# A change to a kernel

A Trainium2 kernel in raw Bass. Each change is traced through the code before it is run; then its result is given, and at the end why.

## The inputs

From the reference program:

~~~python
kernel_name = 'mk_decoder_postln_d1_seqx_r8_066f24'
~~~

The reference program's inputs, by name, type and shape:

~~~text
x: float32 [4, 256, 256]
ctx_512: float32 [4, 256, 64]
L0_attn_w_qkv: float32 [768, 256]
L0_attn_b_qkv: float32 [768]
L0_attn_w_out: float32 [256, 256]
L0_attn_b_out: float32 [256]
L0_xattn_W0: float32 [8, 64, 32]
L0_xattn_a_self0: float32 [8, 32]
L0_xattn_a_neigh0: float32 [8, 32]
L0_xattn_b0: float32 [8, 32]
L0_xattn_W1: float32 [8, 256, 32]
L0_xattn_a_self1: float32 [8, 32]
L0_xattn_a_neigh1: float32 [8, 32]
L0_xattn_b1: float32 [8, 32]
L0_ffn_gate_w: float32 [16, 256]
L0_ffn_expert_gate_w: float32 [16, 176, 256]
L0_ffn_expert_up_w: float32 [16, 176, 256]
L0_ffn_expert_down_w: float32 [16, 256, 176]
L0_ffn_shared_gate_w: float32 [704, 256]
L0_ffn_shared_up_w: float32 [704, 256]
L0_ffn_shared_down_w: float32 [256, 704]
L0_ffn_shared_expert_gate_w: float32 [1, 256]
~~~

## The kernel

This version passes the check below. Parts that the changes do not touch are left out, as marked.

~~~python
import concourse.bass as bass
from concourse import mybir
from contextlib import ExitStack
B, T, D = 4, 256, 256
P = 128
NT = T // P
KD = D // P
NH, DH = 16, 16
SLOT = 64
VS = 32
CF, GH, GO = 64, 8, 32
PTS, ALS, ATS = 8, 5, 8
NE, FE, FS, TOPK = 16, 176, 704, 4
NG = NE + 1
NGP = NG + 1
NF = -(-(NE * FE + FS) // P)
NTT = B * NT
CHUNK = 512
NCH = B * T // CHUNK
EPS = 1e-5
NEG = -1e30
MASK_SCALE = 1e10
CAUSAL = P + T
SMX = 3 * DH + 2
BLOCKS = ((0, 0), (1, 0), (0, 1), (1, 1), (2, 0), (3, 0), (2, 1), (3, 1))
UNITS = 8 * len(BLOCKS)
SLOTS = UNITS + 12
PROJECT_AT = {5: (2, 0), 6: (2, 1), 7: (2, 2), 15: (3, 0), 16: (3, 1), 17: (3, 2)}
ROTATE_AT = {7: (2, 0), 8: (2, 1), 18: (3, 0), 19: (3, 1)}
TURN_AT = {9: 2, 26: 3}
SCORES_AT = {0: (1, 2, 5), 1: (1, 5, 8), 10: (2, 0, 1), 11: (2, 1, 2), 12: (2, 2, 3), 13: (2, 3, 4), 14: (2, 4, 6),
             15: (2, 6, 8), 27: (3, 0, 2), 28: (3, 2, 3), 29: (3, 3, 4), 30: (3, 4, 6), 31: (3, 6, 8)}
MAXIMA_AT = {2: 1, 16: 2, 32: 3}
EXPS_AT = {3: (1, 0, 2), 4: (1, 2, 4), 5: (1, 4, 6), 6: (1, 6, 8), 17: (2, 0, 1), 18: (2, 1, 2), 19: (2, 2, 3),
           20: (2, 3, 4), 21: (2, 4, 6), 22: (2, 6, 8), 33: (3, 0, 2), 34: (3, 2, 3), 35: (3, 3, 4), 36: (3, 4, 6),
           37: (3, 6, 8)}
VALUES_AT = {4: (1, 0, 1), 5: (1, 1, 2), 6: (1, 2, 3), 7: (1, 3, 4), 19: (2, 0, 1), 21: (2, 1, 2), 22: (2, 2, 3),
             23: (2, 3, 4), 34: (3, 0, 1), 36: (3, 1, 2), 37: (3, 2, 3), 38: (3, 3, 4)}
SUMS_AT = {5: (1, 0), 7: (1, 1), 21: (2, 0), 23: (2, 1), 36: (3, 0), 38: (3, 1)}
HEADS_AT = {7: 1, 24: 2, 38: 3}
OUT_AT = {7: 1, 25: 2, 39: 3}
NORM_AT = {7: 1, 26: 2, 39: 3}
XB_AT = {3: 1, 20: 2, 34: 3}
PREPARE_AT = {24: 4, 32: 5}
SPLIT_AT = {49: 0, 53: 1, 57: 2}
TURN_LOGITS_AT = {40: 0, 71: 1}
CENTER_AT = {41: 0, 71: 1}
GATE_EXP_AT = {41: 0, 71: 1}
BEST_AT = {45: 0, 72: 1}
GATES_AT = {46: 0, 73: 1}
TURN_GATES_AT = {48: 0, 74: 1}
def score_bank(i, u):
    if i == 0:
        return u % 2 * 4
    return 6 if i == 1 and u in (0, 2, 4) else 0
def turn_bank(i, n):
    return (0, 1, 4, 5)[n % 4] if i == 0 else n % 2 + (6 if i == 1 else 0)
def project_bank(i, piece):
    return piece if i == 0 else (6, 7, 6)[piece] if i == 1 else 3
AHEAD = 14
FFN_AT = UNITS - 1
LOADS = [(j, (0,)) for j in range(AHEAD)]
for j in range(AHEAD, NF):
    LOADS += [(j, (0, 1))] + ([(j - AHEAD, (1,))] if j < NF - 2 else [])
LOADS += [(AHEAD - 2, (1,)), (AHEAD - 1, (1,))]
FFN = [(w, j, c) for w, (j, cs) in enumerate(LOADS) for c in cs]
LAST = {w: n for n, (w, j, c) in enumerate(FFN)}
WSL, GSL = 3, 4
OUT_STEP = max(n for n, step in enumerate(FFN) if step[2] == 0) + 2
def ffn_bank(n):
    return 6 if n >= 3 and n % 2 else 4
def bank_free(n):
    return n if n < 3 else 0 if n == 3 else n - 1
def experts(j):
    e = min(j * P // FE, NE)
    return e, P if e == NE else min(P, (e + 1) * FE - j * P)
def gate_loads(n):
    return sum(1 if experts(FFN[k][1])[1] == P else 2 for k in range(n % GSL, n + 1, GSL))
class Steps:
    def __init__(self, eng, sem):
        self.eng, self.sem, self.n = eng, sem, 0
    def mark(self, ins):
        ins.then_inc(self.sem, 1)
        self.n += 1
    def wait(self):
        self.eng.wait_ge(self.sem, self.n)
    def link(self, ins):
        self.mark(ins)
        self.wait()
def decoder_layer(nc, xT, x, ctxT, wqkvT, bqkv, woT, bo, W0f, W0r, A0, b0, W1f, W1r, A1, b1,
                  gwT, ffnW, rope_cs, causal_q, causal_k, ident, head_sel, node_onehot, gate_sel,
                  scan_reset, out):
    f32, bf16, f32r = mybir.dt.float32, mybir.dt.bfloat16, mybir.dt.float32r
    ALU = mybir.AluOpType
    ACT = mybir.ActivationFunctionType
    AX = mybir.AxisListType
    ctx = ExitStack()
    with ctx:
        def sb(name, shape, dt=f32):
            return ctx.enter_context(nc.sbuf_tensor(name, shape, dt))
        def sem(name):
            return ctx.enter_context(nc.semaphore(name))
        PS = ctx.enter_context(nc.psum_tensor("PS", [P, 8, 512], f32))
# ... lines 104 to 139 left out
        rstd = sb("rstd", [P, NT])
        mhalf = sb("mhalf", [P, NTT])
        idle_p = sb("idle_p", [P, 1])
        w0r_sb = sb("w0r_sb", [P, KD, CF])
        a0_sb = sb("a0_sb", [P, KD, 2 * GH])
        a1_sb = sb("a1_sb", [P, KD, 2 * GH])
        WC = D + 2 * GH
# ... lines 147 to 186 left out
        gates = nc.dram_tensor("gates", [NG, B * T], f32, kind="Internal").ap()
        WJ = 4 * P + D
        wraw = pT[:, :, :].rearrange("p h q -> p (h q)")[:, 0:WSL * WJ].rearrange("p (s w) -> p s w", s=WSL)
        stats3 = sb("stats3", [P, NTT, 6])
        mv3 = sb("mv3", [P, NTT, 2])
        ve3 = sb("ve3", [P, NTT])
        rstd3 = sb("rstd3", [P, NTT])
        stage_n = x2[0:2 * GH, 0:GH * P // D, :].rearrange("p a c -> p (a c)").rearrange("p (h c) -> p h c", c=P)
        ctx_sb = mk[0:CF, :, :, :].rearrange("p b t c -> p (b t c)").rearrange("p (b n) -> p b n", n=T)
# ... lines 196 to 199 left out
        def keys_turned(i, half):
            if i % 2 == 0:
                return k3T[:, 4 * half:4 * half + 4, :].rearrange("p (k c) n -> p k c n", c=2)
            over = (x2T_hi, x2T_lo)[half]
            return over[:, :, 2 * T:4 * T].rearrange("p k (c n) -> p k c n", n=T)
        def routed(half):
            return PS[:, 2, 0:NTT // 2 * NGP].rearrange("p (t g) -> p t g", g=NGP)
        cb = onehot[:, :, :].bitcast(f32).rearrange("p (s a) t -> p s (a t)", s=GSL)
        whi = q3T[:, :, :, :].rearrange("p i a b -> p (i a b)")[:, 0:WSL * WJ].rearrange("p (s w) -> p s w", s=WSL)
        wlo_a = k3T[:, :, :].rearrange("p a b -> p (a b)")[:, 0:2 * WJ].rearrange("p (s w) -> p s w", s=2)
        wlo_b = q3T[:, :, :, :].rearrange("p i a b -> p (i a b)")[:, WSL * WJ:(WSL + 1) * WJ]
        def wlo(slot, cols):
            return wlo_a[:, slot, cols] if slot < 2 else wlo_b[:, cols]
# ... lines 213 to 215 left out
        names = """tables_loaded consts_loaded wqkv_loaded att_w_loaded gat_w_loaded router_w_loaded xT_loaded xres_loaded ctx_loaded
# ... lines 217 to 223 left out
            cb_loaded3 w_loaded0 w_loaded1 w_loaded2 w_split wd_split pool_step g_ready u_ready silu_done u_used c_used hid_rounded hid_ready
            down_done var3_ready rstd3_ready out_ready out_stored dve_step""".split()
        S = {n: sem(n) for n in names}
        block = ctx.enter_context(nc.Block())
        def unit(n):
            b = n // 8
            g, layer = BLOCKS[b]
            return b, g, layer, n % 8 // 2, n % 2
        @block.sync
        def _(sp):
            def load_x(i, after):
                sp.wait_ge(S["proj_ps"], after)
                sp.dma_start(xT_sb[:], xT[i]).then_inc(S["xT_loaded"], 16)
            def load_residual(i):
                sp.wait_ge(S["y_used"], i)
                sp.dma_start(xres[:], x[i]).then_inc(S["xres_loaded"], 16)
            def place_maxima(i):
                sp.wait_ge(S["negmT_ready"], i + 1)
                for odd in range(2):
                    for part in range(2):
                        row, first = SLOT * odd + 3 * DH + part, (2 * odd + part) * (NH // 2)
                        sp.dma_start(q3T[row:row + 1, i % 2, :, :].bitcast(f32),
                                     negmT[first:first + NH // 2, :].bitcast(f32)).then_inc(S["negT_loaded"], 16)
            def load_hidden(w):
                if w >= WSL:
                    sp.wait_ge(S["wd_split"], w - WSL + 1)
                sp.dma_start(wraw[:, w % WSL, :], ffnW[LOADS[w][0]]).then_inc(S[f"w_loaded{w % WSL}"], 16)
            def store_gates(half):
                sp.wait_ge(S["combT_ready"], half + 1)
                cols = slice(half * CHUNK, (half + 1) * CHUNK)
                sp.dma_start(gates[:, cols], combT[:, cols]).then_inc(S["gates_stored"], 16)
                sp.wait_ge(S["gates_stored"], 16 * (half + 1))
            def load_gates(n):
                w, j, c = FFN[n]
                if n >= GSL:
                    sp.wait_ge(S["c_used"], n - GSL + 1)
                cols = slice(c * CHUNK, (c + 1) * CHUNK)
                e, first = experts(j)
                done = S[f"cb_loaded{n % GSL}"]
                sp.dma_start(cb[0:first, n % GSL, :], gates[e:e + 1, cols].partition_broadcast(first)).then_inc(done, 16)
                if first < P:
                    sp.dma_start(cb[first:P, n % GSL, :],
                                 gates[e + 1:e + 2, cols].partition_broadcast(P - first)).then_inc(done, 16)
            sp.dma_start(xT_sb[:], xT[0]).then_inc(S["xT_loaded"], 16)
            for dst, src in ((rope_sb[:], rope_cs), (identf[:], ident), (maskq[:], causal_q)):
                sp.dma_start(dst, src).then_inc(S["tables_loaded"], 16)
            for dst, src in ((stage_n, node_onehot), (reset_sb[:], scan_reset)):
                sp.dma_start(dst, src).then_inc(S["consts_loaded"], 16)
            for b in range(B):
                sp.dma_start(ctx_sb[:, b, :], ctxT[b]).then_inc(S["ctx_loaded"], 16)
            sp.dma_start(xres[:], x[0]).then_inc(S["xres_loaded"], 16)
            for dst, src in ((w1r_sb[:], W1r), (a1_sb[:], A1), (w1c[:, :, 0:D], W1f)):
                sp.dma_start(dst, src).then_inc(S["gat_w_loaded"], 16)
            load_x(1, 3)
            place_maxima(0)
            load_x(2, 6)
            load_residual(1)
            place_maxima(1)
            load_residual(2)
            load_x(3, 9)
            place_maxima(2)
            load_residual(3)
            place_maxima(3)
            sp.wait_ge(S["pv_done"], 4 * B)
            for w in range(WSL):
                load_hidden(w)
            store_gates(0)
            sp.wait_ge(S["z_ready"], UNITS)
            for n in range(GSL):
                load_gates(n)
            for n in range(GSL, len(FFN)):
                w = FFN[n - GSL][0]
                if LAST[w] == n - GSL and w + WSL < len(LOADS):
                    load_hidden(w + WSL)
                if n == AHEAD + 1:
                    store_gates(1)
                load_gates(n)
            for t in range(NTT):
                sp.wait_ge(S["out_ready"], t + 1)
                sp.dma_start(out[t], y3[:, t, :]).then_inc(S["out_stored"], 16)
            sp.wait_ge(S["out_stored"], 16 * NTT)
        @block.gpsimd
        def _(pool):
            def padding(a):
                return a[:, :, :].bitcast(f32).rearrange("p t (h s) -> p t h s", s=SLOT)
            pool.memset(mhalf[:], -0.5).then_inc(S["setup_zero"], 1)
            pool.memset(onehot[:].bitcast(f32), 0.0).then_inc(S["spread_zero"], 1)
            pool.memset(nsT[:].bitcast(f32), 0.0).then_inc(S["spread_zero"], 1)
            pool.memset(padding(q3)[:, :, :, 3 * DH:SLOT], 0.0).then_inc(S["setup_zero"], 1)
            pool.memset(padding(k3)[:, :, :, 3 * DH:SMX], 1.0).then_inc(S["setup_zero"], 1)
            pool.memset(padding(k3)[:, :, :, SMX:SLOT], 0.0).then_inc(S["setup_zero"], 1)
            vflat = vaug[:, :, :, :, :].rearrange("p a t h v -> p (a t h) v")
            pool.memset(vflat[:, :, DH:DH + 1], 1.0).then_inc(S["setup_zero"], 1)
            pool.memset(vflat[:, :, DH + 1:VS], 0.0).then_inc(S["setup_zero"], 1)
            pool.wait_ge(S["tables_loaded"], 16 * 3)
            pool.tensor_copy(identb[:], identf[:]).then_inc(S["identb_ready"], 1)
            pool.wait_ge(S["setup_zero"], 6)
            def sines(i, t):
                pool.wait_ge(S["qk_biased"], NT * i + t + 1)
                table = rope_sb[:, t, 1, :].unsqueeze(1).broadcast_to([P, 2 * NH, DH])
                pool.tensor_tensor(t2[:, t, :].rearrange("p (h d) -> p h d", d=DH),
                                   qk[:, t, :].rearrange("p (h d) -> p h d", d=DH),
                                   table, ALU.mult).then_inc(S["t2_ready"], 1)
            def split_keys(i, t):
                pool.wait_ge(S["rot_ready"], NT * i + t + 1)
                kv = k3[:, t, :].rearrange("p (h s) -> p h s", s=SLOT)
                src = rot[:, t, NH:2 * NH, :]
                pool.tensor_copy(kv[:, :, 0:DH], src).then_inc(S["k3_hi"], 1)
                pool.tensor_copy(kv[:, :, DH:2 * DH], src)
                pool.wait_ge(S["k3_hi"], NT * i + t + 1)
                pool.tensor_tensor(kv[:, :, 2 * DH:3 * DH], src, kv[:, :, 0:DH].bitcast(f32),
                                   ALU.subtract).then_inc(S["k3_ready"], 1)
            def split_graph_weights():
                pool.wait_ge(S["fold_copied"], 1)
                pool.wait_ge(S["gat_w_loaded"], 16 * 8)
                pool.wait_ge(S["router_w_loaded"], 16)
                pool.tensor_copy(w0h[:], w0c[:]).then_inc(S["gat_hi"], 1)
                pool.tensor_copy(w1h[:], w1c[:]).then_inc(S["gat_hi"], 1)
                pool.tensor_copy(bh[:], b01).then_inc(S["gat_hi"], 1)
                pool.tensor_copy(gw_hi[:], gw_sb[:]).then_inc(S["gat_hi"], 1)
                pool.wait_ge(S["gat_hi"], 4)
                pool.tensor_tensor(w0l[:], w0c[:], w0h[:].bitcast(f32), ALU.subtract)
                pool.tensor_tensor(bl[:], b01, bh[:].bitcast(f32), ALU.subtract)
                pool.tensor_tensor(gw_lo[:], gw_sb[:], gw_hi[:].bitcast(f32), ALU.subtract)
                pool.tensor_tensor(w1l[:], w1c[:], w1h[:].bitcast(f32), ALU.subtract).then_inc(S["gat_w_ready"], 1)
            def add_output_bias(i):
                pool.wait_ge(S["xres_loaded"], 16 * (i + 1))
                pool.tensor_tensor(xb[:], xres[:], bo_sb[:].unsqueeze(1).broadcast_to([P, NT, D]),
                                   ALU.add).then_inc(S["xb_ready"], 1)
            def mask_pair(i, a):
                pool.wait_ge(S["exp_done"], 8 * i + a + 1)
                h = 2 * a % PTS
                blocks = pT[:, h:h + 2, 0:2 * P]
                pool.affine_select(blocks, blocks, [[0, 2], [0, 2], [1, P]], ALU.is_ge, 0.0, base=0,
                                   channel_multiplier=-1).then_inc(S["masked"], 1)
            def inverse_deviation(n):
                pool.wait_ge(S["var_ready"], n + 1)
                pool.tensor_tensor(rstd[:], vareps[:], mhalf[:, 0:NT], ALU.pow).then_inc(S["rstd_ready"], 1)
            chain = Steps(pool, S["pool_step"])
            def split_part(cols, w, done):
                slot = w % WSL
                if w >= WSL:
                    pool.tensor_tensor(idle_p[:], mhalf[:, 0:1], mhalf[:, 0:1], ALU.mult)
                chain.link(pool.tensor_copy(whi[:, slot, cols], wraw[:, slot, cols]))
                pool.tensor_tensor(wlo(slot, cols), wraw[:, slot, cols], whi[:, slot, cols].bitcast(f32),
                                   ALU.subtract).then_inc(S[done], 1)
            def split_gate_up(w):
                pool.wait_ge(S[f"w_loaded{w % WSL}"], 16 * (w // WSL + 1))
                if w >= WSL:
                    pool.wait_ge(S["u_ready"], LAST[w - WSL] + 1)
                split_part(slice(0, 4 * P), w, "w_split")
            def split_down(w):
                if w >= WSL:
                    pool.wait_ge(S["down_done"], LAST[w - WSL] + 1)
                split_part(slice(4 * P, WJ), w, "wd_split")
            sines(0, 0)
            sines(0, 1)
            split_keys(0, 0)
            split_keys(0, 1)
            pool.wait_ge(S["ctx_loaded"], 16 * B)
            pool.tensor_copy(ctx_hi, ctx_sb).then_inc(S["ctx_split"], 1)
            pool.wait_ge(S["ctx_split"], 1)
            pool.tensor_tensor(ctx_lo, ctx_sb, ctx_hi.bitcast(f32), ALU.subtract).then_inc(S["ctx_split"], 1)
# ... lines 387 to 399 left out
            for n in range(SLOTS):
                if n in EXPS_AT:
                    i, first, end = EXPS_AT[n]
                    for a in range(first, end):
                        mask_pair(i, a)
                if n in XB_AT:
                    add_output_bias(XB_AT[n])
                if n in NORM_AT:
                    inverse_deviation(normed)
                    normed += 1
                if n in ROTATE_AT:
                    sines(*ROTATE_AT[n])
                if n - 1 in ROTATE_AT:
                    split_keys(*ROTATE_AT[n - 1])
                if n % 8 == 3 and 11 <= n < UNITS + 8 and BLOCKS[n // 8 - 1][1] == 1:
                    inverse_deviation(normed)
                    normed += 1
                if n in SPLIT_AT:
                    pool.wait_ge(S["st_ready"], 8 * B)
                    pool.wait_ge(S["pv_done"], 4 * B)
                    pool.wait_ge(S["z_ready"], n)
                    split_gate_up(SPLIT_AT[n])
                    split_down(SPLIT_AT[n])
                if n > FFN_AT + 2:
                    w = n - FFN_AT - 3 + WSL
                    split_gate_up(w)
                    if w > WSL:
                        split_down(w - 1)
            for w in range(SLOTS - FFN_AT - 3 + WSL, len(LOADS)):
                split_gate_up(w)
                split_down(w - 1)
            split_down(len(LOADS) - 1)
            for c in range(NCH):
                tiles = slice(4 * c, 4 * c + 4)
                pool.wait_ge(S["var3_ready"], c + 1)
                pool.tensor_tensor(rstd3[:, tiles], ve3[:, tiles], mhalf[:, tiles],
                                   ALU.pow).then_inc(S["rstd3_ready"], 1)
        @block.scalar
        def _(act):
            act.dma_start(wqkv_sb[:], wqkvT).then_inc(S["wqkv_loaded"], 16)
            for dst, src in ((bqkv_sb[:], bqkv.partition_broadcast(P)), (wo_sb[:], woT),
                             (bo_sb[:], bo.partition_broadcast(P))):
                act.dma_start(dst, src).then_inc(S["att_w_loaded"], 16)
            for dst, src in ((w0r_sb[:], W0r), (a0_sb[:], A0), (w0c[:, 0:D], W0f),
                             (b01[:, 0, :], b0), (b01[:, 1, :], b1)):
                act.dma_start(dst, src).then_inc(S["gat_w_loaded"], 16)
            act.dma_start(gw_sb[:], gwT).then_inc(S["router_w_loaded"], 16)
            act.wait_ge(S["consts_loaded"], 16 * 2)
            act.wait_ge(S["spread_zero"], 1)
            for t in range(NT):
                act.activation(onehot[0:2 * GH, :, t * P:(t + 1) * P], stage_n, ACT.Copy).then_inc(S["sel_ready"], 1)
            def turned_qk(i, n):
                act.wait_ge(S["qkT_ps"], 8 * i + n + 1)
                t, half, which = n // 4, n % 2, (n % 4) // 2
                cols = slice(t * P, (t + 1) * P)
                if which == 0:
                    dst = q3T[:, i % 2, 4 * half:4 * half + 4, cols].rearrange("p (k c) n -> p k c n", c=2)
                else:
                    dst = keys_turned(i, half)[:, :, :, cols]
                act.activation(dst, PS[:, turn_bank(i, n), :].rearrange("p (k c n) -> p k c n", c=2, n=P),
                               ACT.Copy).then_inc(S["qkT_ready"], 1)
            def numerators(i, a):
                act.wait_ge(S["st_ready"], 8 * i + a + 1)
                if a >= 4:
                    act.wait_ge(S["pv_done"], 4 * i + (a - 4) // 2 + 1)
                elif i:
                    act.wait_ge(S["pv_done"], 4 * (i - 1) + 2 + a // 2 + 1)
                base = 0 if i else a % 2 * 4
                act.activation(pT[:, 2 * a % PTS:2 * a % PTS + 2, :], PS[:, base:base + 2, 0:CAUSAL], ACT.Exp,
                               scale=DH ** -0.5).then_inc(S["exp_done"], 1)
            def attention_sums(i, half):
                act.wait_ge(S["pv_done"], 4 * i + 2 * half + 2)
                act.activation(sums[:, half, :], PS[:, 2, :], ACT.Copy).then_inc(S["sums_copied"], 1)
            def attention_out(i):
                act.wait_ge(S["oT_ps"], i + 1)
                act.activation(oT[:], PS[:, 2, :].rearrange("p (k t) -> p k t", k=KD), ACT.Copy).then_inc(S["oT_ready"], 1)
            def features(b):
                act.wait_ge(S["feat_ps"], b + 1)
                act.activation(feat[:, BLOCKS[b][0] % 2, :, :, :].rearrange("p t h o -> p (t h o)"), PS[:, 3, :],
                               ACT.Copy).then_inc(S["feat_ready"], 1)
            def leak(n):
                act.wait_ge(S["z_ready"], n + 1)
                if n >= ALS:
                    act.wait_ge(S["aT_ps"], n - ALS + 1)
                act.activation(al[:, n % ALS, :, :].rearrange("p r c -> p (r c)"), PS[:, 4 + n % 2, :],
                               ACT.Copy).then_inc(S["lr_done"], 1)
            def exps(n):
                b, g, layer, pair, t = unit(n)
                act.wait_ge(S["v_masked"], n + 1)
                for r in range(2):
                    a, h = al[:, n % ALS, r, :], 2 * pair + r
                    ins = act.activation(a, a, ACT.Exp, scale=-1.0, bias=gmin[:, g % 2, t * GH + h:t * GH + h + 1],
                                         accum_out=gsum[:, g % 2, t, h:h + 1])
                ins.then_inc(S["alpha_ready"], 1)
            def feature_sums(b):
                act.wait_ge(S["gpv_done"], 2 * (b + 1))
                if b:
                    act.wait_ge(S["gfeat_ps"], b)
                act.activation(gacc[:], PS[:, 7, :], ACT.Copy).then_inc(S["gacc_copied"], 1)
            def elu_exp(b):
                act.wait_ge(S["gneg_ready"], b + 1)
                act.activation(gneg[:], gneg[:], ACT.Exp).then_inc(S["gexp_ready"], 1)
            def copy_logits(g):
                act.wait_ge(S["logit_ps"], g + 1)
                if g == 2:
                    act.wait_ge(S["logits_turned"], 1)
                act.activation(logitsT[:, g % 2 * T:(g % 2 + 1) * T], PS[0:NGP, 3, 0:T], ACT.Copy).then_inc(S["logit_copied"], 1)
            def gate_exps(half):
                tiles = slice(4 * half, 4 * half + 4)
                act.wait_ge(S["gate_centered"], half + 1)
                act.activation(r_b[:, tiles, :], r_a[:, tiles, :], ACT.Exp).then_inc(S["gate_exp"], 1)
                act.activation(r_t[:, tiles], routed(half)[:, :, NE], ACT.Exp, scale=-1.0).then_inc(S["gate_exp"], 1)
            def silu(n):
                act.wait_ge(S["g_ready"], n + 1)
                if n >= 2:
                    act.wait_ge(S["u_used"], n - 1)
                act.activation(sg[:, n % 2, :], PS[:, ffn_bank(n), :], ACT.Silu).then_inc(S["silu_done"], 1)
            def round_hidden(n):
                act.wait_ge(S["c_used"], n + 1)
                if n >= 2:
                    act.wait_ge(S["down_done"], n - 1)
                act.activation(hid_hi[:, n % 2, :], hid[:, n % 2, :], ACT.Copy).then_inc(S["hid_rounded"], 1)
# ... lines 522 to 540 left out
            for n in range(SLOTS):
# ... lines 542 to 544 left out
                if n in EXPS_AT:
                    i, first, end = EXPS_AT[n]
                    numerators(i, first)
                if n % 8 == 3 and 11 <= n < UNITS + 8:
                    elu_exp(n // 8 - 1)
                if n in SUMS_AT and SUMS_AT[n][1]:
                    attention_sums(*SUMS_AT[n])
                if n < UNITS:
# ... lines 553 to 555 left out
                if n in EXPS_AT:
                    for a in range(first + 1, end):
                        numerators(i, a)
                if n in SUMS_AT and not SUMS_AT[n][1]:
                    attention_sums(*SUMS_AT[n])
                if n in HEADS_AT:
                    attention_out(HEADS_AT[n])
                if n % 8 == 6 and 14 <= n < UNITS + 8:
                    g, layer = BLOCKS[n // 8 - 1]
                    if layer == 0:
                        features(n // 8 + 1)
                    else:
                        copy_logits(g)
                if n % 8 == 1 and 9 <= n < UNITS + 8:
                    feature_sums(n // 8 - 1)
                if n - 1 in PREPARE_AT:
# ... lines 572 to 576 left out
                if n >= FFN_AT:
                    silu(n - FFN_AT)
            for n in range(SLOTS - FFN_AT, len(FFN)):
                round_hidden(n - 1)
                silu(n)
            round_hidden(len(FFN) - 1)
        @block.tensor
        def _(pe):
            def fold_scores():
                pe.wait_ge(S["gat_w_loaded"], 16 * 8)
                for k in range(KD):
                    pe.matmul(PS[0:CF, 6, 0:2 * GH], w0r_sb[:, k, :], a0_sb[:, k, :], start=(k == 0), stop=(k == KD - 1))
                for f in range(KD):
                    for k in range(KD):
                        mm = pe.matmul(PS[:, 7, f * 2 * GH:(f + 1) * 2 * GH], w1r_sb[:, k, f * P:(f + 1) * P], a1_sb[:, k, :],
                                       start=(k == 0), stop=(k == KD - 1))
                mm.then_inc(S["gat_fold_ps"], 1)
            def project_qk(i, t, bank):
                for k in range(KD):
                    mm = pe.matmul(PS[:, bank, :], xT_sb[:, k, t * P:(t + 1) * P], wqkv_sb[:, k, 0:2 * D],
                                   start=(k == 0), stop=(k == KD - 1))
                mm.then_inc(S["proj_ps"], 1)
            def project_v(i, bank):
                for t in range(NT):
                    for k in range(KD):
                        mm = pe.matmul(PS[:, bank, t * D:(t + 1) * D], xT_sb[:, k, t * P:(t + 1) * P],
                                       wqkv_sb[:, k, 2 * D:3 * D], start=(k == 0), stop=(k == KD - 1))
                mm.then_inc(S["proj_ps"], 1)
            def project(i, piece):
# ... lines 606 to 617 left out
                else:
                    project_v(i, project_bank(i, piece))
            def turn_qk(i, first=0, end=8):
                deep = 2 if i else 4
                for n in range(first, end):
# ... lines 623 to 665 left out
            def turn_maxima(i):
                pe.wait_ge(S["negm_ready"], i + 1)
                for t in range(NT):
                    mm = pe.transpose(PS[0:2 * NH, 0, t * P:(t + 1) * P], negm2[:, t, :].bitcast(f32), identf[:])
                mm.then_inc(S["negmT_ps"], 1)
# ... lines 671 to 707 left out
            def turn_sums(i):
                pe.wait_ge(S["sums_copied"], 2 * (i + 1))
                pe.wait_ge(S["exp_done"], 8 * (i + 1))
                for t in range(NT):
                    for f in range(NH // 4):
                        c0 = (f % 2) * T + t * P
                        mm = pe.transpose(PS[:, t, f * P:(f + 1) * P], sums[:, f // 2, c0:c0 + P], identf[:])
                mm.then_inc(S["sums_ps"], 1)
            def turn_heads(i):
                pe.wait_ge(S["on_ready"], i + 1)
                for t in range(NT):
                    for k in range(KD):
                        mm = pe.transpose(PS[:, 2, k * T + t * P:k * T + (t + 1) * P],
                                          o_sb[:, t, k * P:(k + 1) * P], identf[:])
                mm.then_inc(S["oT_ps"], 1)
            def output_projection(i):
                pe.wait_ge(S["oT_ready"], i + 1)
                for t in range(NT):
                    for k in range(KD):
                        mm = pe.matmul(PS[:, 0, t * D:(t + 1) * D], oT[:, k, t * P:(t + 1) * P], wo_sb[:, k, :],
                                       start=(k == 0), stop=(k == KD - 1))
                mm.then_inc(S["y_ready"], 1)
            def node_terms(b):
                g, layer = BLOCKS[b]
                if layer == 0:
                    return [(lambda t: ctx_hi[:, g, t * P:(t + 1) * P], lambda c: w0h[:, c]),
                            (lambda t: ctx_lo[:, g, t * P:(t + 1) * P], lambda c: w0h[:, c]),
                            (lambda t: ctx_hi[:, g, t * P:(t + 1) * P], lambda c: w0l[:, c])]
                return [(lambda t, a=a, k=k: a[:, k, t * P:(t + 1) * P], lambda c, w=w, k=k: w[:, k, c])
                        for k in range(KD) for a, w in ((ghT_hi, w1h), (ghT_lo, w1h), (ghT_hi, w1l))]
            def node_scores(b):
                terms = node_terms(b)
                for t in range(NT):
                    for n, (a, w) in enumerate(terms):
                        mm = pe.matmul(PS[:, 3, t * 2 * GH:(t + 1) * 2 * GH], a(t), w(slice(D, WC)), start=(n == 0),
                                       stop=(n == len(terms) - 1), skip_group_check=True)
                mm.then_inc(S["sc_ps"], 1)
            def turn_node_scores(b):
                pe.wait_ge(S["st2_ready"], b + 1)
                for part in range(2):
                    for t in range(NT):
                        c0 = (1 - part) * T + t * P
                        src = st2[:, t, 2 * part:2 * part + 2, :].bitcast(f32).rearrange("p a h -> p (a h)")
                        mm = pe.transpose(PS[0:2 * GH, 3, c0:c0 + P], src, identf[:])
                mm.then_inc(S["stT_ps"], 1)
            def node_features(b):
# ... lines 754 to 756 left out
                for t in range(NT):
                    for n, (a, w) in enumerate(terms):
                        mm = pe.matmul(PS[:, 3, t * D:(t + 1) * D], a(t), w(slice(0, D)), start=(n == 0),
                                       stop=(n == len(terms) - 1), skip_group_check=True)
                        if n == 0:
                            for part in (bh, bl):
# ... lines 763 to 780 left out
            def turn_alpha(n):
                pe.wait_ge(S["alpha_ready"], n + 1)
                if n:
                    pe.wait_ge(S["aT_ready"], n)
                else:
                    pe.wait_ge(S["smax_done"], 8 + 5)
                for a in range(4):
                    m = a % 2
                    mm = pe.transpose(PS[:, 6, a * P:(a + 1) * P], al[:, n % ALS, a // 2, m * P:(m + 1) * P], identf[:])
                mm.then_inc(S["aT_ps"], 1)
            def weigh_features(m):
# ... lines 792 to 794 left out
                if half == 0:
                    pe.wait_ge(S["feat_ready"], b + 1)
                    if b:
                        pe.wait_ge(S["gacc_copied"], b)
                first = 4 * m % ATS
                for k in range(NT):
                    for h in range(4):
                        units = aT[:, first + h // 2 * 2:first + h // 2 * 2 + 2, h % 2 * 2 + k, :]
                        mm = pe.matmul(PS[GO * h:GO * (h + 1), 7, half * T:(half + 1) * T].rearrange("p (t c) -> p t c", t=NT),
                                       feat[:, g % 2, k, 4 * half + h, :], units, start=(k == 0), stop=(k == NT - 1),
                                       skip_group_check=True)
                mm.then_inc(S["gpv_done"], 1)
            def turn_features(b):
                pe.wait_ge(S["gacc_copied"], b + 1)
                if b < 2:
                    pe.wait_ge(S["v_ready"], b + 3)
                elif b in (4, 7):
                    pe.wait_ge(S["logit_copied"], 2 if b == 4 else 3)
                else:
                    pe.wait_ge(S["feat_ready"], {2: 5, 3: 6, 5: 7, 6: 8}[b])
                for a in range(4):
                    c0 = a % 2 * T + a // 2 * P
                    mm = pe.transpose(PS[:, 3, a * P:(a + 1) * P], gacc[:, c0:c0 + P], identf[:])
                mm.then_inc(S["gfeat_ps"], 1)
            def turn_layer_out(b):
                g, layer = BLOCKS[b]
                pe.wait_ge(S["gh_ready"], b + 1)
                for t in range(NT):
                    for k in range(KD):
                        src = gh[:, t, k * P:(k + 1) * P] if layer == 0 else x2[:, NT * g + t, k * P:(k + 1) * P]
                        mm = pe.transpose(PS[:, 3, k * T + t * P:k * T + (t + 1) * P], src, identf[:])
                mm.then_inc(S["ghT_ps"], 1)
            def router_logits(b):
                g = BLOCKS[b][0]
                pe.wait_ge(S["ghT_ready"], b + 1)
                n = 0
                for k in range(KD):
                    for a, w in ((x2T_hi, gw_hi), (x2T_lo, gw_hi), (x2T_hi, gw_lo)):
                        mm = pe.matmul(PS[0:NGP, 3, 0:T], w[:, k, :], a[:, k, g * T:(g + 1) * T],
                                       start=(n == 0), stop=(n == 3 * KD - 1))
                        n += 1
                mm.then_inc(S["logit_ps"], 1)
            def turn_logits(half):
                pe.wait_ge(S["logit_copied"], 2 * half + 2)
                if half == 0:
                    pe.wait_ge(S["oT_ready"], B)
                for t in range(NTT // 2):
                    mm = pe.transpose(PS[:, 2, t * NGP:(t + 1) * NGP], logitsT[:, t * P:(t + 1) * P],
                                      identf[0:NGP, 0:NGP])
                mm.then_inc(S["logits_turned"], 1)
            def turn_gates(half):
                pe.wait_ge(S["comb_ready"], half + 1)
                if half == 0:
                    pe.wait_ge(S["y_used"], B)
                for t in range(NTT // 2):
                    mm = pe.transpose(PS[0:NG, 1 + half, t * P:(t + 1) * P], comb[:, NTT // 2 * half + t, :], identf[:])
                mm.then_inc(S["combT_ps"], 1)
            def gate_up(n):
                w, j, c = FFN[n]
                slot = w % WSL
                pe.wait_ge(S["w_split"], w + 1)
                if n == 0:
                    pe.wait_ge(S["lr_done"], UNITS)
                elif n == 3:
                    pe.wait_ge(S["aT_ready"], UNITS)
                    pe.wait_ge(S["gacc_copied"], len(BLOCKS))
                for which, used, ready in ((0, "silu_done", "g_ready"), (1, "u_used", "u_ready")):
                    bank = ffn_bank(n) + which
                    if bank_free(n):
                        pe.wait_ge(S[used], bank_free(n))
                    s = 0
                    for k in range(KD):
                        cols = slice((2 * which + k) * P, (2 * which + k + 1) * P)
                        for lhs, a in ((whi[:, slot, cols], x2T_hi), (whi[:, slot, cols], x2T_lo), (wlo(slot, cols), x2T_hi)):
                            mm = pe.matmul(PS[:, bank, :], lhs, a[:, k, c * CHUNK:(c + 1) * CHUNK],
                                           start=(s == 0), stop=(s == 3 * KD - 1))
                            s += 1
                    mm.then_inc(S[ready], 1)
            def down(n):
                w, j, c = FFN[n]
                slot, cols = w % WSL, slice(4 * P, WJ)
                first = n == 0 if c == 0 else n == AHEAD + 1
                last = n == OUT_STEP - 2 if c == 0 else n == len(FFN) - 1
                pe.wait_ge(S["hid_ready"], n + 1)
                pe.wait_ge(S["wd_split"], w + 1)
                if first:
                    pe.wait_ge(S["combT_ready"], c + 1)
                for t in range(CHUNK // P):
                    bank, out_cols = 2 * c + t // 2, slice((t % 2) * D, (t % 2 + 1) * D)
                    for s, (a, wd) in enumerate(((hid_hi, whi[:, slot, cols]), (hid_lo, whi[:, slot, cols]),
                                                 (hid_hi, wlo(slot, cols)))):
                        mm = pe.matmul(PS[:, bank, out_cols], a[:, n % 2, t * P:(t + 1) * P], wd,
                                       start=(first and s == 0 and t % 2 == 0), stop=(last and s == 2),
                                       skip_group_check=True)
                mm.then_inc(S["down_done"], 1)
            pe.wait_ge(S["wqkv_loaded"], 16)
            pe.wait_ge(S["xT_loaded"], 16)
            project_qk(0, 0, 0)
            project_qk(0, 1, 1)
            project_v(0, 2)
            pe.wait_ge(S["tables_loaded"], 16 * 3)
            pe.wait_ge(S["identb_ready"], 1)
            pe.wait_ge(S["att_w_loaded"], 48)
            fold_scores()
            turn_qk(0)
            for u in range(8):
# ... lines 901 to 937 left out
            for n in range(SLOTS):
                if 0 < n <= UNITS:
                    turn_alpha(n - 1)
                if n in EXPS_AT:
                    i, first, end = EXPS_AT[n]
                    scoresT(i, first)
                if n in VALUES_AT:
                    j, q0, q1 = VALUES_AT[n]
# ... lines 946 to 955 left out
                if n in MAXIMA_AT:
                    turn_maxima(MAXIMA_AT[n])
                if n % 8 == 2 and 10 <= n < UNITS + 8:
                    turn_features(n // 8 - 1)
                if n in PREPARE_AT:
# ... lines 961 to 966 left out
                if n - 1 in PREPARE_AT:
                    turn_node_scores(PREPARE_AT[n - 1])
                if n % 4 == 1 and 5 <= n <= UNITS + 1:
                    weigh_features((n - 5) // 4)
                if n in EXPS_AT:
                    for a in range(first + 1, end):
                        scoresT(i, a)
                if n % 8 == 4 and 12 <= n < UNITS + 8:
                    turn_layer_out(n // 8 - 1)
                if n % 8 == 5 and 13 <= n < UNITS + 8:
                    b = n // 8 - 1
                    if BLOCKS[b][1]:
                        router_logits(b)
                    else:
                        pe.wait_ge(S["ghT_ready"], b + 1)
                        node_scores(b + 2)
                        turn_node_scores(b + 2)
                if n % 8 == 6 and 14 <= n < UNITS + 8 and BLOCKS[n // 8 - 1][1] == 0:
                    node_features(n // 8 + 1)
                if n - 1 in PREPARE_AT:
# ... lines 987 to 1000 left out
                if n > FFN_AT + 1:
                    down(n - FFN_AT - 2)
            for n in range(SLOTS - FFN_AT, len(FFN)):
                gate_up(n)
                down(n - 2)
            down(len(FFN) - 2)
            down(len(FFN) - 1)
        @block.vector
        def _(dve):
            chain = Steps(dve, S["dve_step"])
            def fold_weights():
                dve.wait_ge(S["gat_fold_ps"], 1)
                chain.mark(dve.tensor_copy(w0c[:, D:WC], PS[0:CF, 6, 0:2 * GH]))
                chain.mark(dve.tensor_copy(w1c[:, :, D:WC], PS[:, 7, 0:KD * 2 * GH].rearrange("p (k c) -> p k c", k=KD)))
                chain.wait()
                dve.tensor_copy(gmin[:, 0, 0:1], mhalf[:, 0:1]).then_inc(S["fold_copied"], 1)
            def add_bias(i, piece):
                dve.wait_ge(S["proj_ps"], 3 * i + piece + 1)
# ... lines 1019 to 1050 left out
            def row_maxima(i, u):
                dve.wait_ge(S["s_ready"], 8 * i + u + 1)
                b = score_bank(i, u)
                dve.tensor_reduce(negm[:, 0, 2 * u:2 * u + 2], PS[:, b:b + 2, 0:P], AX.X, ALU.max, negate=True)
                dve.tensor_reduce(negm[:, 1, 2 * u:2 * u + 2], PS[:, b:b + 2, P:CAUSAL], AX.X, ALU.max,
                                  negate=True).then_inc(S["smax_done"], 1)
            def split_maxima(i):
                dve.wait_ge(S["smax_done"], 8 * (i + 1))
                src = negm[:].rearrange("p t (a r) -> p t r a", r=2)
                parts = negm2[:].rearrange("p t (r s a) -> p t r s a", r=2, s=2)
                chain.link(dve.tensor_copy(parts[:, :, :, 0, :], src))
                dve.tensor_tensor(parts[:, :, :, 1, :], src, parts[:, :, :, 0, :].bitcast(f32),
                                  ALU.subtract).then_inc(S["negm_ready"], 1)
            def turned_maxima(i):
                dve.wait_ge(S["negmT_ps"], i + 1)
                if i:
                    dve.wait_ge(S["negT_loaded"], 16 * 4 * i)
                dve.tensor_copy(negmT[:], PS[0:2 * NH, 0, 0:T]).then_inc(S["negmT_ready"], 1)
            def attention_over_sums(i):
                dve.wait_ge(S["sums_ps"], i + 1)
                o_ps = PS[:, 0:2, :].rearrange("p t (h d) -> p t h d", d=VS)
                chain.link(dve.reciprocal(orec[:], o_ps[:, :, :, DH]))
                dve.tensor_tensor(o_sb[:].rearrange("p t (h d) -> p t h d", d=DH), o_ps[:, :, :, 0:DH],
                                  orec[:].unsqueeze(3).broadcast_to([P, NT, NH, DH]), ALU.mult).then_inc(S["on_ready"], 1)
            def first_residual(i):
                dve.wait_ge(S["y_ready"], i + 1)
                dve.wait_ge(S["xb_ready"], i + 1)
                dve.tensor_tensor(resid1[:], PS[:, 0, :].rearrange("p (t d) -> p t d", t=NT), xb[:],
                                  ALU.add).then_inc(S["y_used"], 1)
                dve.wait_ge(S["y_used"], i + 1)
                moments(resid1)
            def moments(resid):
                for t in range(NT):
                    chain.mark(dve.bn_stats(stats[:, t, :], resid[:, t, :]))
                chain.wait()
                for t in range(NT):
                    chain.mark(dve.bn_aggr(meanvar[:, t, :], stats[:, t, :]))
                chain.wait()
                dve.tensor_scalar(vareps[:], meanvar[:, :, 1], EPS, None, ALU.add).then_inc(S["var_ready"], 1)
            def normed(count, resid, target):
                dve.wait_ge(S["rstd_ready"], count + 1)
                for t in range(NT):
                    ins = dve.tensor_scalar(target[:, t, :], resid[:, t, :], meanvar[:, t, 0:1], rstd[:, t:t + 1],
                                            ALU.subtract, ALU.mult)
                return ins
            def mask(i, count):
                chain.link(normed(count, resid1, x1[:, i]))
                chain.link(dve.tensor_scalar(mk[:, i % 2], x1[:, i], 1.0, -MASK_SCALE, ALU.subtract, ALU.mult))
            def split_scores(b):
                dve.wait_ge(S["sc_ps"], b + 1)
                src = PS[:, 3, 0:NT * 2 * GH].rearrange("p (t w h) -> p t w h", t=NT, h=GH)
                chain.link(dve.tensor_scalar(st2[:, :, 0:4:2, :], src, -1.0, None, ALU.mult))
                for t in range(NT):
                    ins = dve.scalar_tensor_tensor(st2[:, t, 1:4:2, :], src[:, t], -1.0, st2[:, t, 0:4:2, :].bitcast(f32),
                                                   ALU.mult, ALU.subtract)
                ins.then_inc(S["st2_ready"], 1)
            def turned_scores(b):
                dve.wait_ge(S["stT_ps"], b + 1)
                if b >= 2:
                    dve.wait_ge(S["z_ready"], 8 * (b - 1))
                elif b == 0:
                    dve.wait_ge(S["spread_zero"], 2)
                dve.tensor_copy(nsT[0:2 * GH, BLOCKS[b][0] % 2, :], PS[0:2 * GH, 3, :]).then_inc(S["stT_ready"], 1)
            def mask_and_min(n):
                b, g, layer, pair, t = unit(n)
                dve.wait_ge(S["lr_done"], n + 1)
                al2 = al[:, n % ALS, :, :].rearrange("p r c -> p (r c)")
                chain.link(dve.scalar_tensor_tensor(al2, al2, 0.2, al2, ALU.mult, ALU.min))
                for r in range(2):
                    c = t * GH + 2 * pair + r
                    a = al[:, n % ALS, r, :]
                    ins = dve.tensor_tensor_reduce(out=a, in0=a, in1=mk[:, g % 2, t, :], scale=1.0, scalar=3.4e38,
                                                   op0=ALU.add, op1=ALU.min, accum_out=gmin[:, g % 2, c:c + 1])
                ins.then_inc(S["v_masked"], 1)
            def turned_alpha(n):
                dve.wait_ge(S["aT_ps"], n + 1)
                if n >= ATS:
                    dve.wait_ge(S["gpv_done"], (n - ATS) // 4 + 1)
                dve.tensor_copy(aT[:, n % ATS, :, :],
                                PS[:, 6, :].rearrange("p (a c) -> p a c", c=P)).then_inc(S["aT_ready"], 1)
            def divide(b):
                g = BLOCKS[b][0]
                dve.wait_ge(S["alpha_ready"], 8 * (b + 1))
                chain.link(dve.reciprocal(grec[:], gsum[:, g % 2]))
                dve.wait_ge(S["gfeat_ps"], b + 1)
                chain.link(dve.tensor_tensor(gy[:].rearrange("p t (h o) -> p t h o", o=GO),
                                             PS[:, 3, :].rearrange("p (t h o) -> p t h o", t=NT, o=GO),
                                             grec[:].unsqueeze(3).broadcast_to([P, NT, GH, GO]), ALU.mult))
                dve.tensor_scalar(gneg[:], gy[:], 0.0, None, ALU.min).then_inc(S["gneg_ready"], 1)
            def layer_out(b):
                g, layer = BLOCKS[b]
                dve.wait_ge(S["gexp_ready"], b + 1)
                ins = dve.scalar_tensor_tensor(gh[:], gneg[:], -1.0, gy[:], ALU.add, ALU.max)
                if layer == 0:
                    ins.then_inc(S["gh_ready"], 1)
                else:
                    chain.link(ins)
                    chain.link(dve.tensor_tensor(resid2[:], gh[:], x1[:, g], ALU.add))
                    moments(resid2)
            def turned_layer_out(b):
                g, layer = BLOCKS[b]
                dve.wait_ge(S["ghT_ps"], b + 1)
                src = PS[:, 3, :].rearrange("p (k n) -> p k n", k=KD)
                if layer == 0:
                    hi, lo = ghT_hi[:], ghT_lo[:]
                else:
                    hi, lo = x2T_hi[:, :, g * T:(g + 1) * T], x2T_lo[:, :, g * T:(g + 1) * T]
                chain.link(dve.tensor_copy(hi, src))
                dve.tensor_tensor(lo, src, hi.bitcast(f32), ALU.subtract).then_inc(S["ghT_ready"], 1)
            def wide(a):
                return a.unsqueeze(2).broadcast_to([P, NTT // 2, NE])
            def center_logits(half):
                tiles = slice(4 * half, 4 * half + 4)
                dve.wait_ge(S["logits_turned"], half + 1)
                logits = routed(half)[:, :, 0:NE]
                chain.link(dve.tensor_reduce(r_s[:, tiles], logits, AX.X, ALU.max))
                dve.tensor_tensor(r_a[:, tiles, :], logits, wide(r_s[:, tiles]), ALU.subtract).then_inc(S["gate_centered"], 1)
            def best_experts(half):
                tiles = slice(4 * half, 4 * half + 4)
# ... lines 1170 to 1182 left out
            def share_gates(half):
# ... lines 1184 to 1199 left out
                r.link(dve.tensor_scalar(r_t[:, tiles], r_t[:, tiles], 1.0, None, ALU.add))
                dve.reciprocal(comb[:, tiles, NE], r_t[:, tiles]).then_inc(S["comb_ready"], 1)
            def turned_gates(half):
                dve.wait_ge(S["combT_ps"], half + 1)
                dve.tensor_copy(combT[:, half * CHUNK:(half + 1) * CHUNK], PS[0:NG, 1 + half, :]).then_inc(S["combT_ready"], 1)
            def hidden(n):
# ... lines 1206 to 1210 left out
                dve.wait_ge(loaded, 16 * gate_loads(n))
                dve.tensor_tensor(hid[:, buf, :], cb[:, n % GSL, :], hu[:, buf, :], ALU.mult).then_inc(S["c_used"], 1)
                if n >= 2:
                    dve.wait_ge(S["down_done"], n - 1)
# ... lines 1215 to 1217 left out
            def output_moments(c):
                dve.wait_ge(S["down_done"], max(n for n, step in enumerate(FFN) if step[2] == c) + 1)
                for b in range(2 * c, 2 * c + 2):
                    chain.mark(dve.tensor_tensor(res3[:, 2 * b:2 * b + 2, :],
# ... lines 1222 to 1231 left out
                dve.tensor_scalar(ve3[:, 4 * c:4 * c + 4], mv3[:, 4 * c:4 * c + 4, 1], EPS, None,
                                  ALU.add).then_inc(S["var3_ready"], 1)
            def normed_output(c):
                dve.wait_ge(S["rstd3_ready"], c + 1)
                for t in range(4 * c, 4 * c + 4):
                    dve.tensor_scalar(y3[:, t, :], res3[:, t, :], mv3[:, t, 0:1], rstd3[:, t:t + 1],
                                      ALU.subtract, ALU.mult).then_inc(S["out_ready"], 1)
# ... lines 1239 to 1327 left out
            for n in range(SLOTS - FFN_AT - 1, len(FFN)):
# ... lines 1329 to 1331 left out
                if n == OUT_STEP + 1:
                    normed_output(0)
            dve.wait_ge(S["gh_ready"], len(BLOCKS))
            output_moments(1)
            normed_output(1)
def layouts(np, a):
    c = np.ascontiguousarray
    def rows(w):
        return c(w.reshape(-1, P, w.shape[-1]).transpose(1, 0, 2))
# ... lines 1341 to 1408 left out
_ORDER = ["xT", "x", "ctxT", "wqkvT", "bqkv", "woT", "bo", "W0f", "W0r", "A0", "b0", "W1f", "W1r", "A1", "b1",
          "gwT", "ffnW", "rope_cs", "causal_q", "causal_k", "ident", "head_sel", "node_onehot", "gate_sel",
          "scan_reset"]
def kernel(**inputs):
# ... lines 1413 to 1420 left out
    for name in _ORDER:
        a = np.ascontiguousarray(arrays[name])
        sent[f"in_{name}"] = a
        args.append(nc.dram_tensor(f"in_{name}", a.shape, mybir.dt.from_np(a.dtype), kind="ExternalInput").ap())
    out = nc.dram_tensor("out_0", (NTT, P, D), mybir.dt.float32, kind="ExternalOutput").ap()
# ... lines 1426 to 1429 left out
~~~

## The check

Each version is built for the chip and then run in the instruction-level simulator with its race detector on. The run must end, and the outputs must be finite and agree with the reference within bounds. A version can fail by a data race, a semaphore race, a deadlock, NaN or inf, wrong values, a read of memory that it has not written, or a refusal by the build. The simulator fills memory that was never written with NaN and refuses most reads of bytes that still belong to an earlier tile.

## Change 1, to the kernel above

~~~diff
--- before.py
+++ after.py
@@ -57,15 +57,12 @@
     return (0, 1, 4, 5)[n % 4] if i == 0 else n % 2 + (6 if i == 1 else 0)
 def project_bank(i, piece):
     return piece if i == 0 else (6, 7, 6)[piece] if i == 1 else 3
-AHEAD = 14
 FFN_AT = UNITS - 1
-LOADS = [(j, (0,)) for j in range(AHEAD)]
-for j in range(AHEAD, NF):
-    LOADS += [(j, (0, 1))] + ([(j - AHEAD, (1,))] if j < NF - 2 else [])
-LOADS += [(AHEAD - 2, (1,)), (AHEAD - 1, (1,))]
+LOADS = [(j, (c,)) for c in range(NCH) for j in range(NF)]
 FFN = [(w, j, c) for w, (j, cs) in enumerate(LOADS) for c in cs]
 LAST = {w: n for n, (w, j, c) in enumerate(FFN)}
 WSL, GSL = 3, 4
+SECOND = min(n for n, step in enumerate(FFN) if step[2] == 1)
 OUT_STEP = max(n for n, step in enumerate(FFN) if step[2] == 0) + 2
 def ffn_bank(n):
     return 6 if n >= 3 and n % 2 else 4
@@ -291,13 +288,14 @@
             sp.wait_ge(S["z_ready"], UNITS)
             for n in range(GSL):
                 load_gates(n)
-            for n in range(GSL, len(FFN)):
-                w = FFN[n - GSL][0]
-                if LAST[w] == n - GSL and w + WSL < len(LOADS):
+            for n in range(2, len(FFN)):
+                w = FFN[n - 2][0]
+                if w + WSL < len(LOADS):
                     load_hidden(w + WSL)
-                if n == AHEAD + 1:
+                if n == SECOND:
                     store_gates(1)
-                load_gates(n)
+                if n >= GSL:
+                    load_gates(n)
             for t in range(NTT):
                 sp.wait_ge(S["out_ready"], t + 1)
                 sp.dma_start(out[t], y3[:, t, :]).then_inc(S["out_stored"], 16)
@@ -359,6 +357,11 @@
             def inverse_deviation(n):
                 pool.wait_ge(S["var_ready"], n + 1)
                 pool.tensor_tensor(rstd[:], vareps[:], mhalf[:, 0:NT], ALU.pow).then_inc(S["rstd_ready"], 1)
+            def output_deviations(c):
+                tiles = slice(4 * c, 4 * c + 4)
+                pool.wait_ge(S["var3_ready"], c + 1)
+                pool.tensor_tensor(rstd3[:, tiles], ve3[:, tiles], mhalf[:, tiles],
+                                   ALU.pow).then_inc(S["rstd3_ready"], 1)
             chain = Steps(pool, S["pool_step"])
             def split_part(cols, w, done):
                 slot = w % WSL
@@ -428,12 +431,10 @@
             for w in range(SLOTS - FFN_AT - 3 + WSL, len(LOADS)):
                 split_gate_up(w)
                 split_down(w - 1)
+                if w == OUT_STEP + 1:
+                    output_deviations(0)
             split_down(len(LOADS) - 1)
-            for c in range(NCH):
-                tiles = slice(4 * c, 4 * c + 4)
-                pool.wait_ge(S["var3_ready"], c + 1)
-                pool.tensor_tensor(rstd3[:, tiles], ve3[:, tiles], mhalf[:, tiles],
-                                   ALU.pow).then_inc(S["rstd3_ready"], 1)
+            output_deviations(1)
         @block.scalar
         def _(act):
             act.dma_start(wqkv_sb[:], wqkvT).then_inc(S["wqkv_loaded"], 16)
@@ -873,7 +874,7 @@
             def down(n):
                 w, j, c = FFN[n]
                 slot, cols = w % WSL, slice(4 * P, WJ)
-                first = n == 0 if c == 0 else n == AHEAD + 1
+                first = n == 0 if c == 0 else n == SECOND
                 last = n == OUT_STEP - 2 if c == 0 else n == len(FFN) - 1
                 pe.wait_ge(S["hid_ready"], n + 1)
                 pe.wait_ge(S["wd_split"], w + 1)
~~~

### Trace

1. The diff, hunk by hunk.
 - Constants: `AHEAD` goes, `LOADS` becomes one entry per (c, j), `SECOND` is new; `FFN`, `LAST` and `OUT_STEP` change value.
 - Sync loop: starts at n=2, loads weight slot (n+1)%3 of `wraw`, calls `store_gates(1)` at `SECOND`, and calls `load_gates` only from n=4. Semaphores: `wd_split`, `w_loaded*`, `c_used`, `cb_loaded*`, `combT_ready`, `gates_stored`.
 - GpSimd: new helper `output_deviations(c)` on `ve3`, `mhalf`, `rstd3`, with `var3_ready` and `rstd3_ready`.
 - GpSimd tail loop: `output_deviations(0)` at w == OUT_STEP+1 and `output_deviations(1)` at the end, in place of the final loop.
 - `down`: `first` for c=1 is n == SECOND, touching PSUM banks 2 and 3.

2. Numbers. NF = ceil((16*176+704)/128) = ceil(27.5) = 28, and NCH = 1024/512 = 2. New `LOADS` has 56 entries and `FFN` has 56 steps with w = n, j = n%28 and c = n//28. So LAST[w] = w, SECOND = 28, OUT_STEP = 27+2 = 29. Every (j, c) occurs once. Before, there were 42 loads and also 56 steps. `ffnW[LOADS[w][0]]` takes j, at most 27, so it is in range.

3. Is each weight loaded exactly once and in order? Loads 0, 1, 2 come from `for w in range(WSL)`. Iteration n gives load n+1: n=2 gives 3, n=28 gives 29, n=54 gives 55; n=55 has w+3 = 56 and is skipped. All 56 are covered.

4. Can an earlier load overwrite `wraw` in use? `load_hidden(n+1)` waits `wd_split` >= n-1, so `split_down(n-2)` has finished, and that was the previous tenant of slot (n+1)%3. For load 3 the wait is 1, for load 29 it is 27, for load 55 it is 53. The gate/up columns of that tenant are read earlier on the same engine. For tenants from 3 on, `split_gate_up(w+1)` and its linked wait also lie between. The Trainium skill (GPSIMD Engine Reference) warns that consecutive Pool instructions are no barrier between cores, but each core processes its own share in order, and the semaphore fires only when all eight are done. The tenant is finished.

5. `w_loaded*`: loads w and w+3 share a semaphore. The later one is issued only after `wd_split` shows that w was consumed, hence that its full 16 had arrived. Pool waits 16*(w//3+1): 32 for load 3, 160 for load 29, 304 for load 55. Two loads never share a semaphore in flight.

6. Gate rows. `load_gates(0..3)` run before the loop, and n=2,3 skip them, so none is doubled. At n=4 the wait is `c_used` >= 1, at n=28 it is 25, at n=55 it is 52. `gate_loads(n)` recomputes counts from the new `FFN`; for j=21, e=15 and first=min(128, 2816-2688)=128, one DMA on both sides. Step 28 is the first with c=1, and `store_gates(1)` stands before `load_gates(28)` and waits `gates_stored` >= 32, the full count of both stores. DRAM order is closed.

7. Can the sync queue lock up because it now waits on `wd_split` before loading gates? At n=5 it waits `wd_split` >= 4, that is `split_down(3)`. Pool reaches it in slot 67 after `split_gate_up(4)`, whose load was issued at n=3. That needs `u_ready` >= 2 (`gate_up(1)`, slot 64) and `down_done` >= 1 (`down(0)`, slot 65). `down(0)` uses gates 0, already loaded. In general iteration n needs `down_done` >= n-4 and `u_ready` >= n-3, which depend on gates up to n-5 and weights up to n-4. At n=28 that is `down(23)` and `gate_up(24)`; at n=54, `down(49)` and `gate_up(50)`. All lie behind the sync queue's position, so no cycle.

8. Pool coverage: slots 66..75 split gate/up 3..12, and the tail runs w=13..55. `split_down(w-1)` runs to 54, then 55 follows. Overwriting `whi`/`wlo` waits `u_ready` >= w-2 and `down_done` >= w-2, which with LAST[w-3]=w-3 means the old slot was read. For w=30: 28 and 28. No operand slot is rewritten early.

9. PSUM accumulation. c=0 uses banks 0,1 for n=0..27, with stop at n == 27. c=1 uses banks 2,3 for n=28..55, with start only at n=28, t even, s=0. By the Trainium skill (PSUM), that start clears the bank's bits, so the odd t overwrites its own columns on its first product and then accumulates. `down(28)` waits `combT_ready` >= 2, so the DVE read of bank 2 from `turn_gates(1)` is over. Bank 3's last use was the logits: `turn_logits(1)` waits `logit_copied` >= 4 well before. No other group opens in those banks.

10. The output statistics now run mid-stream. Does DVE at n == 30 in `normed_output(0)` wait for ever? It needs `rstd3_ready` >= 1, from Pool after `split_gate_up(30)` and `split_down(29)`. Those need `u_ready` >= 28, `down_done` >= 27, and load 30, issued at sync n=29 with `wd_split` >= 28. All are reachable without DVE step 31. Leaving Pool's call at the end would have stopped here, since later splits need later hidden steps; the moved call prevents that.

11. Pool in turn waits `var3_ready` >= 1 from `output_moments(0)`, which waits `down_done` >= 28. The call site is in the omitted lines 1329 to 1331; the printed `n == OUT_STEP + 1` must follow it. At DVE step 29, `down(27)` follows `gate_up(29)` on PE, needing `w_split` >= 30, which Pool gives at w=29 before its new wait. A hidden(30) placed ahead of `normed_output(0)` needs `w_split` >= 31, also given before the new wait. No cycle in any of these placements.

12. `rstd3` and `ve3`: columns 0:4 and 4:8 are separate, written before their semaphore counts of 1 and 2. Both operands are SBUF fp32, legal on GpSimd. `output_moments(0)` reads banks 0,1 while PE writes 2 to 7, so that read shares no bank with PE.

13. Bytes live at the new times: `res3` and `y3` are written from about step 29 while `gate_up` still reads `x2T_hi` and `x2T_lo` columns 512 to 1023. Where `res3` and `y3` live is in omitted lines, as is any remaining use of `AHEAD`. Nothing printed shows an overlap, and the question stays unproved. `combT` columns 512 onward also stay live until sync step 28; no later writer is printed.

14. Weighing: no fault is found in the printed lines. The riskiest new access is the mid-stream `normed_output(0)` read of `rstd3`, closed by `output_deviations(0)` at `w == OUT_STEP + 1`. The remaining risk is an unseen alias of `y3` or `res3`, which would be a data race. The forecast is a pass.

Verdict before the run: it passes the check (chance of passing: 82 in 100).

### Result

The version passed the check.

## Why change 1 passed

A near version deadlocked:

~~~text
DeadlockException: Deadlock detected!
simulate(): machine quiescent with 5 timeline(s) still parked — deadlock:
  Core 0: PL is stuck at I-1140 (EventSemaphore, just before kernel.py:368): w_loaded1 (Sem183) is 288 and must be >= 304. Everything found on this core that adds to it has run; SP I-338 (DMACopy, kernel.py:247) is the last in program order.
  Core 0: PE is stuck at I-5806 (EventSemaphore, just before kernel.py:869): w_split (Sem185) is 55 and must be >= 56. PL I-1144 (TensorTensor, kernel.py:370) would add 1, but comes 3 instructions after I-1140, where PL is stuck.
[cut]
~~~

From that version to this one:

~~~diff
--- before.py
+++ after.py
@@ -289,11 +289,12 @@
             for n in range(GSL):
                 load_gates(n)
-            for n in range(GSL, len(FFN)):
-                w = FFN[n - GSL][0]
-                if LAST[w] == n - GSL and w + WSL < len(LOADS):
+            for n in range(2, len(FFN)):
+                w = FFN[n - 2][0]
+                if w + WSL < len(LOADS):
                     load_hidden(w + WSL)
                 if n == SECOND:
                     store_gates(1)
-                load_gates(n)
+                if n >= GSL:
+                    load_gates(n)
             for t in range(NTT):
                 sp.wait_ge(S["out_ready"], t + 1)
~~~

Each `split_gate_up(w)` waits `w_loaded{w % WSL}` >= 16 * (w // WSL + 1), so the code demands all 56 loads, each exactly once. Loads 0 to 2 precede the loop. `for n in range(2, len(FFN))` with `w = FFN[n - 2][0]` then issues load n+1: 3 at n=2, up to 55 at n=54. At n=55, w is 53 and the bound stops it.

The near version kept `range(GSL, len(FFN))` and `FFN[n - GSL][0]`. With one step per load that gives load n-1, so its last trip, n=55, issued load 54. Load 55 belongs to slot 1, whose semaphore got 18 loads, 288, against the needed 304. That is Pool's wait in the message. PE then waits for `w_split` 56 at 55, the add that Pool never reaches.

The rule comes from the code's counts, confirmed by the message. In the kernel before the change the offset of GSL just sufficed: its 42 loads serve 56 steps, the last three loads (39 to 41) serve the last four (52 to 55), so `LAST[38]` is 51 and load 41 is issued on the last trip, n=55.

Starting at 2 brings in trips before any gate reload, so `if n >= GSL` keeps `load_gates` from repeating gates 2 and 3. The earlier request for a weight slot remains guarded by `sp.wait_ge(S["wd_split"], w - WSL + 1)`, which `split_down(n-2)` meets without needing a later load.

The trace in hindsight. The forecast was right. Step 3 decided it: it enumerated the loads to 55, the one the near version lost; steps 5 and 7 closed the count of 304 and the cycle. Step 7 is false in one place: "weights up to n-4". In the printed tail `down(n-5)` follows `gate_up(n-3)` on PE, so weights up to n-3 are needed; the sync queue has issued these too, and the conclusion holds.

Step 14 named the mid-stream `rstd3` read as riskiest; the near version has the same calls and ran past them, since Pool stopped only at w=55, so its failure does not concern that read. Step 11 rested on the left-out call site of `output_moments(0)`, and step 13 on the unseen placement of `res3` and `y3`. The pass settles both for the simulator; the chip was not run.

To carry over. When a schedule changes how many steps each load serves, enumerate the loads that the prefetch loop issues, including its last trip, and compare the total per slot with the consumer's final wait.
